# A change to a kernel

A Trainium2 kernel in raw Bass. Each change is traced through the code before it is run; then its result is given, and at the end why.

## The inputs

The reference program's inputs, by name, type and shape:

~~~text
x: float32 [4, 1024, 256]
ctx_768: float32 [4, 64, 192]
L0_xattn_Wq: float32 [256, 256]
L0_xattn_bq: float32 [256]
L0_xattn_Wk: float32 [192, 256]
L0_xattn_bk: float32 [256]
L0_xattn_Wv: float32 [192, 256]
L0_xattn_bv: float32 [256]
L0_ffn_Wg: float32 [8, 256]
L0_ffn_W1: float32 [8, 256, 1024]
L0_ffn_b1: float32 [8, 1024]
L0_ffn_W2: float32 [8, 1024, 256]
L0_ffn_b2: float32 [8, 256]
~~~

## The kernel

This version passes the check below. Parts that the changes do not touch are left out, as marked.

~~~python
from contextlib import ExitStack
import concourse.bass as bass
from concourse import mybir
P = 128
F32 = mybir.dt.float32
F32R = mybir.dt.float32r
BF16 = mybir.dt.bfloat16
I32 = mybir.dt.int32
ALU = mybir.AluOpType
ACT = mybir.ActivationFunctionType
AX = mybir.AxisListType
EPS = 1e-5
ROUNDER = 12582912.0
TOP_K = 2
CAP_RATIO = 1.05
def upto(value):
    return max(value, 0) if isinstance(value, int) else value
def xattn_moe(nc, x, ctx, Wq, bq, Wk, bk, Wv, bv, Wg, W1, b1, W2, b2, out):
    B, S, D = x.shape
    T = B * S
    KEYS, CD = ctx.shape[1:]
    E, _, H = W1.shape
    C = int(round(TOP_K * T * CAP_RATIO / E))
    TILES = T // P
    PAIRS = TILES // 2
    PB = PAIRS // B
    KD = D // P
    HC = H // P
    CR = CD - P
    ST = -(-C // P)
    UT = 3
    UE = ST // UT
    LAST = (C - (ST - 1) * P + 1) // 2 * 2
    SLOTS = ST * P
    MOST = SLOTS + C - 1 - ((ST - 1) * P + LAST)
    UNITS = E * UE
    BODY = 2 * UE
    ROW = D + E
    NT = E * ST
    KG = KEYS + E + 1
    XW = ROW + 1
    XR = 8
    STEPS = PAIRS + 5
    CH = 8
    EARLY = TILES - CH
    assert TILES == 4 * CH
    CHOICES = TOP_K * E
    CHUNKS = TILES // CH
    BIG = 8192
    HALF_ROW = (P - 1) / (2.0 * P)
    assert (ST - 1) * P + LAST <= MOST < SLOTS and CHOICES * TILES == 512 and CHOICES * CH == P and T + P <= BIG
    assert KD == 2 and PB == 4 and ST % UT == 0 and UE == 3 and KEYS == 64 and P < CD <= 2 * P and TILES % 2 == 0
    with ExitStack() as stack:
        def sb(name, shape, dt=F32):
            return stack.enter_context(nc.sbuf_tensor(name, shape, dt))
        def sem(name):
            return stack.enter_context(nc.semaphore(name))
        rows_dram = nc.dram_tensor("rows_scratch", (T + P, ROW), F32).ap()
        bank = [stack.enter_context(nc.psum_tensor(f"bank{i}", [P, 512], F32)) for i in range(8)]
# ... lines 60 to 62 left out
        ident = sb("ident", [P, P])
        zeros = sb("zeros", [P, ROW])
        b1_sb = sb("b1_sb", [E * HC, P])
        b1T = sb("b1T", [P, E * HC])
# ... lines 67 to 73 left out
        trash_gelu = sb("trash_gelu", [P, 1])
        gathered = sb("gathered", [P, 3, UT, ROW])
        early = ExitStack()
        def tmp(name, shape, dt=F32):
            return early.enter_context(nc.sbuf_tensor(name, shape, dt))
# ... lines 79 to 86 left out
        before = tmp("before", [P, P], BF16)
# ... lines 88 to 95 left out
        wk_sb = tmp("wk_sb", [P, 2, D])
        wv_sb = tmp("wv_sb", [P, 2, ROW])
        ctx_sb = tmp("ctx_sb", [P, 2, CD])
        ctxT = tmp("ctxT", [P, 2, B * KEYS])
# ... lines 100 to 104 left out
        bv_wide = tmp("bv_wide", [P, KD, P])
        bv_sb = tmp("bv_sb", [P, ROW])
        wqT = tmp("wqT", [P, KD, D])
        wvT = tmp("wvT", [P, KD, CD])
        keyT = tmp("keyT", [P, KD, B * KEYS])
        a_raw = tmp("a_raw", [P, KD, B * KEYS])
        a_sb = tmp("a_sb", [P, KD, B, KG])
        c_sb = tmp("c_sb", [P, B * KEYS])
        v_sb = tmp("v_sb", [P, B, 2, ROW])
        wg_sb = tmp("wg_sb", [E, D])
        wg_mean = tmp("wg_mean", [E, 2])
# ... lines 116 to 128 left out
        pT = tmp("pT", [P, 2, P])
        x1 = tmp("x1", [P, 2, 2, ROW])
        stat2 = tmp("stat2", [P, 2, 2, 6])
        mv2 = tmp("mv2", [P, 2, 2, 2])
# ... lines 133 to 135 left out
        shift2 = tmp("shift2", [P, 2, 2])
        rows = tmp("rows", [P, 4, 2, ROW])
        gmax = tmp("gmax", [P, 2, 4])
        gsub = tmp("gsub", [P, TILES, E])
# ... lines 140 to 167 left out
        h_f32 = sb("h_f32", [P, 3, UT * P])
        h_hi = [sb(f"h_hi{i}", [P, HC, UT * P], F32R) for i in range(2)]
        h_lo = [sb(f"h_lo{i}", [P, HC, UT * P], F32R) for i in range(2)]
        y_sum = sb("y_sum", [P, UT, D])
        y_out = sb("y_out", [P, UT, D])
        ctx_in, wk_in, wq_in, wv_in = sem("ctx_in"), sem("wk_in"), sem("wq_in"), sem("wv_in")
        bq_in, b1_in, wg_in = sem("bq_in"), sem("b1_in"), sem("wg_in")
        consts, routing_consts = sem("consts"), sem("routing_consts")
        zeroed = sem("zeroed")
        filled = sem("filled")
        prep_pe = sem("prep_pe")
        ctxT_copied, ctxT_doubled, wqT_copied, key_made = sem("ctxT_copied"), sem("ctxT_doubled"), sem("wqT_copied"), sem("key_made")
        wg_centred, small_copied, bq_wide_made, bv_wide_made = sem("wg_centred"), sem("small_copied"), sem("bq_wide_made"), sem("bv_wide_made")
        a_copied, c_copied, a_centred = sem("a_copied"), sem("c_copied"), sem("a_centred")
        wvT_copied, vg_copied, values_zeroed, values_made = sem("wvT_copied"), sem("vg_copied"), sem("values_zeroed"), sem("values_made")
        pool_waits, act_waits, dve_waits, pe_waits = sem("pool_waits"), sem("act_waits"), sem("dve_waits"), sem("pe_waits")
        x_in = [sem(f"x_in{i}") for i in range(XR)]
        xT_made, xT_copied, scores_made, scores_read = sem("xT_made"), sem("xT_copied"), sem("scores_made"), sem("scores_read")
        xg_copied = sem("xg_copied")
        ssq_made, var1_made, rstd1_made = sem("ssq_made"), sem("var1_made"), sem("rstd1_made")
        score_scaled = sem("score_scaled")
        probs_made, pT_made, pT_copied, att_made = sem("probs_made"), sem("pT_made"), sem("pT_copied"), sem("att_made")
        pinv_made, x1_made, stats2_made, mv2_made = sem("pinv_made"), sem("x1_made"), sem("stats2_made"), sem("mv2_made")
        var2_made, rstd2_made, shift2_made = sem("var2_made"), sem("rstd2_made"), sem("shift2_made")
        rows0_made, rows1_made = sem("rows0_made"), sem("rows1_made")
        x1_stored = [sem(f"x1_stored{i}") for i in range(2)]
        rows_stored = [sem(f"rows_stored{i}") for i in range(2)]
        gmax_made, gsub_made, gexp_made, gsum_made, ginv_made, rows_gated = (
            sem("gmax_made"), sem("gsub_made"), sem("gexp_made"), sem("gsum_made"), sem("ginv_made"),
            sem("rows_gated"))
        route = sem("route")
        same_choice_made = sem("same_choice_made")
        counts_made, counts_copied, place_made = sem("counts_made"), sem("counts_copied"), sem("place_made")
        iota_scaled = sem("iota_scaled")
        token_rows_made = sem("token_rows_made")
        tile_hot_made, hot_made, hot_free = sem("tile_hot_made"), sem("hot_made"), sem("hot_free")
        table_made, slots_ready = sem("table_made"), sem("slots_ready")
        w1_in, w2_in = sem("w1_in"), sem("w2_in")
        b2_in = [sem("b2_in0"), sem("b2_in1")]
        w1_hi_made, w1_lo_made, w2_hi_made, w2_lo_made = sem("w1_hi_made"), sem("w1_lo_made"), sem("w2_hi_made"), sem("w2_lo_made")
        rows_in = [sem(f"rows_in{i}") for i in range(3)]
        first_in = [sem(f"first_in{i}") for i in range(UT)]
        gelu_loaded = sem("gelu_loaded")
        unit_token_made, gate_copied = sem("unit_token_made"), sem("gate_copied")
        turned, in_hi_made, in_lo_made = sem("turned"), sem("in_hi_made"), sem("in_lo_made")
        up_made, gelu_made, h_hi_made, h_lo_made = sem("up_made"), sem("gelu_made"), sem("h_hi_made"), sem("h_lo_made")
        down_made, y_summed, y_ready, y_added = sem("down_made"), sem("y_summed"), sem("y_ready"), sem("y_added")
        x_pairs = x.rearrange("b s d -> (b s) d").rearrange("(n t p) d -> n p t d", t=2, p=P)
        out_pairs = out[0:T, :].rearrange("(n t p) d -> n p t d", t=2, p=P)
        rows_batches = rows_dram[0:T, :].rearrange("(n t p) d -> n p t d", t=4, p=P)
        w1_view = W1.rearrange("e (k p) h -> e p k h", p=P)
        w2_view = W2.rearrange("e (c p) d -> e p c d", p=P)
        def one(view, i):
            if isinstance(i, int):
                return view[i]
            names = "abc"[:len(view.shape) - 1]
            return view[bass.ds(i, 1)].rearrange(f"o {' '.join(names)} -> (o {names[0]}) {' '.join(names[1:])}")
        def cols(ap, start, size):
            return ap[:, start:start + size] if isinstance(start, int) else ap[:, bass.ds(start, size)]
        def due(s, lag):
            return 0 <= s - lag < PAIRS
        def batch_due(s):
            return s >= 6 and s % 2 == 0
        def routing_due(s, lag):
            chunk, rest = divmod(s - 9 - lag, CH // 2)
            return chunk if rest == 0 and 0 <= chunk < CHUNKS - 1 else None
        def steps_of_part3(eng, step):
            with eng.Fori(0, UNITS // BODY - 1) as it:
                for u in range(BODY):
                    step(it, u, False)
            for u in range(BODY):
                step(UNITS // BODY - 1, u, True)
        def tile_rows(u, j):
            return LAST if u % UE == UE - 1 and j == UT - 1 else P
        def token_rows(u, j):
            return C - (ST - 1) * P if u % UE == UE - 1 and j == UT - 1 else P
        def unit_cols(u):
            return (UT - 1) * P + tile_rows(u, UT - 1)
# ... lines 246 to 250 left out
        def _(sp):
            def load_x(pair, ring):
                sp.dma_start(x_sb[:, ring, :, 0:D], x_pairs[pair]).then_inc(x_in[ring], 16)
# ... lines 254 to 265 left out
            sp.dma_start(wv_sb[0:CR, 1, 0:D], Wv[P:CD, :]).then_inc(wv_in, 16)
            sp.dma_start(bv_sb[:, 0:D], bv.rearrange("(o d) -> o d", o=1).to_broadcast([P, D])).then_inc(wv_in, 16)
            sp.wait_ge(zeroed, 1)
            quarter = P // 4
            for i, stored in enumerate(x1_stored + rows_stored):
                sp.dma_start(rows_dram[T + i * quarter:T + (i + 1) * quarter, :], zeros[0:quarter, :]).then_inc(stored, 16)
            def load_w1(e):
                sp.dma_start(w1_raw[:], one(w1_view, e)).then_inc(w1_in, 16)
            def load_w2(e):
                sp.dma_start(w2_raw[:], one(w2_view, e)).then_inc(w2_in, 16)
            def load_b2(e, ring):
                sp.dma_start(b2_wide[:, ring], (b2[e:e + 1] if isinstance(e, int) else b2[bass.ds(e, 1)]).to_broadcast([P, D])).then_inc(b2_in[ring], 16)
# ... lines 278 to 286 left out
                sp.dma_start(out_pairs[pair], x1[:, pair % 2, :, 0:D]).then_inc(x1_stored[pair % 2], 16)
            def step3(it, u, last):
                e = 2 * it + u // UE
                if last and u >= UE:
                    return
                if u % UE == 0:
                    sp.wait_ge(w1_hi_made, 4 * e + 4)
                    sp.wait_ge(w1_lo_made, 4 * e + 4)
                    load_w1(e + 1)
                    sp.wait_ge(w2_hi_made, 4 * e + 4)
                    sp.wait_ge(w2_lo_made, 4 * e + 4)
                    load_w2(e + 1)
                    sp.wait_ge(y_summed, UT * UE * e + UT)
                    load_b2(e + 1, (u // UE + 1) % 2)
            sp.wait_ge(rows_in[1], 16 * UT)
            steps_of_part3(sp, step3)
            sp.wait_ge(y_added, 16 * (UT * UNITS + UT))
        @block.gpsimd
        def _(pool):
            n = 0
            def const(ins):
                nonlocal n
                n += 1
                ins.then_inc(consts, 1)
            small = dict(allow_small_or_imprecise_dtypes=True)
            pool.sem_inc(rows0_made, 1)
            pool.wait_ge(zeroed, 2)
            for start, stop in ((0, 48), (48, 96), (96, P)):
                pool.dma_start(out[T + start:T + stop, :], zeros[start:stop, 0:D]).then_inc(y_added, 16)
            const(pool.affine_select(out=ident[:], in_=ones[:], compare_op=ALU.is_equal, fill=0.0, base=0, pattern=[[-1, P]], channel_multiplier=1))
            const(pool.memset(minus_half[:], -0.5))
            const(pool.memset(a_sb[:, :, :, KG - 1:KG], -float(D) ** -1.5))
            pool.memset(v_sb[:], 0.0).then_inc(values_zeroed, 1)
            const(pool.memset(gathered[:], 0.0))
            pool.wait_ge(consts, n)
            def routing_constants(part):
                if part == 0:
                    pool.iota(expert_no[:, 0], [[0, TILES], [ST, E]], base=-NT, channel_multiplier=0, **small).then_inc(filled, 1)
                    pool.iota(expert_no[:, 1], [[0, TILES], [-ST, E]], base=NT + 1, channel_multiplier=0, **small).then_inc(filled, 1)
                    pool.iota(row0[:], [[0, 1]], base=0, channel_multiplier=1, **small).then_inc(routing_consts, 1)
                if part == 1:
                    pool.wait_ge(filled, 2)
                    pool.tensor_scalar(first_slot[:, 0], expert_no[:, 0], 1.0, -HALF_ROW, ALU.mult, ALU.add).then_inc(routing_consts, 1)
                    pool.tensor_scalar(first_slot[:, 1], expert_no[:, 1], 1.0, HALF_ROW - (C - 1.0) / P, ALU.mult, ALU.add).then_inc(routing_consts, 1)
                if part == 2:
                    pool.iota(iota_odd[:], [[2, P], [0, CH]], base=1 - P, channel_multiplier=0, **small).then_inc(routing_consts, 1)
                    pool.iota(trash[:], [[0, 1]], base=T - BIG, channel_multiplier=1, **small).then_inc(routing_consts, 1)
                if part == 3:
                    pool.iota(iota_tile[:, 0], [[1, NT], [0, CH]], base=-NT, channel_multiplier=0, **small).then_inc(routing_consts, 1)
                    pool.iota(iota_tile[:, 1], [[-1, NT], [0, CH]], base=NT + 1, channel_multiplier=0, **small).then_inc(routing_consts, 1)
                if part == 4:
                    pool.iota(tile_no[:, 0], [[1, TILES]], base=-3 * BIG // P, channel_multiplier=0, **small).then_inc(routing_consts, 1)
                    pool.iota(tile_no[:, 1], [[1, TILES]], base=-2 * BIG // P, channel_multiplier=0, **small).then_inc(routing_consts, 1)
                    pool.memset(ones_bf[:], 1.0).then_inc(routing_consts, 1)
                    pool.memset(before[:], 1.0 / P).then_inc(filled, 1)
                if part == 5:
                    pool.wait_ge(filled, 3)
                    pool.affine_select(out=before[:], in_=before[:], compare_op=ALU.is_gt, fill=0.0, base=0, pattern=[[1, P]], channel_multiplier=-1).then_inc(routing_consts, 1)
                if part in (6, 7):
                    k = part - 6
                    pool.wait_ge(same_choice_made, 1)
                    pool.tensor_scalar(later[:].rearrange("p (c k t e) -> p c k t e", c=CHUNKS, k=TOP_K, t=CH)[:, :, k], same_choice[:, k].rearrange("p (c t e) -> p c t e", c=1, t=1).to_broadcast([P, CHUNKS, CH, E]), 1.0 / P, None, ALU.mult).then_inc(filled, 1)
                if part == 8:
                    pool.wait_ge(filled, 5)
                    pool.affine_select(out=later[:], in_=later[:], compare_op=ALU.is_gt, fill=0.0, base=0, pattern=[[CH * E, CHUNKS], [CH * E, TOP_K], [1, CH * E]], channel_multiplier=-1).then_inc(routing_consts, 1)
            def step1(s):
                if s < 9:
                    routing_constants(s)
                if due(s, 1):
# ... lines 356 to 358 left out
                    if p > 1:
                        pool.wait_ge(scores_read, p - 1)
                    pool.tensor_scalar(var1[:, r], ssq[:, r], 1.0, EPS, ALU.mult, ALU.add).then_inc(var1_made, 1)
                    pool.wait_ge(var1_made, p + 1)
                    pool.tensor_tensor(rstd1[:, r], var1[:, r], minus_half[:], ALU.pow).then_inc(rstd1_made, 1)
                if due(s, 4):
# ... lines 365 to 367 left out
                    pool.wait_ge(rows1_made, p)
                    pool.tensor_scalar(var2[:, r], mv2[:, r, :, 1], 1.0, EPS, ALU.mult, ALU.add)
                    pool.tensor_scalar(nmean2[:, r], mv2[:, r, :, 0], -1.0, 0.0, ALU.mult, ALU.add).then_inc(var2_made, 1)
                    pool.wait_ge(var2_made, p + 1)
                    pool.tensor_tensor(rstd2[:, r], var2[:, r], minus_half[:], ALU.pow).then_inc(rstd2_made, 1)
# ... lines 373 to 375 left out
                    pool.wait_ge(rows_stored[ring // 2], 16 * (p // 4 + 1))
                    pool.tensor_scalar(rows[:, ring, 0], x1[:, r, 0], rstd2[:, r, 0:1], shift2[:, r, 0:1], ALU.mult, ALU.add).then_inc(rows0_made, 1)
            for s in range(STEPS):
                step1(s)
            def unit_tokens(it, u):
                unit, index = BODY * it + u, u % BODY
                pool.tensor_copy(unit_token[:, index], cols(slot_token, UT * unit, UT)).then_inc(unit_token_made, 1)
            def gather(it, u, j):
                ring, index, n_rows = u % 3, u % BODY, tile_rows(u, j)
                if j == 0:
                    pool.wait_ge(unit_token_made, BODY * it + u + 1)
                    pool.sem_inc(pool_waits, 1)
                pool.indirect_dma_start(
                    gathered[0:n_rows, ring, j, :], None, rows_dram[:, :],
                    bass.IndirectOffsetOnAxis(ap=unit_token[0:n_rows, index, j:j + 1], axis=0),
                ).then_inc(rows_in[ring], 16)
# ... lines 392 to 405 left out
            def step3(it, u, last):
# ... lines 407 to 412 left out
                for j in range(UT):
# ... lines 414 to 419 left out
                    pool.indirect_dma_start(
                        out[:, :], bass.IndirectOffsetOnAxis(ap=unit_token[0:n_rows, u, j:j + 1], axis=0),
                        y_out[0:n_rows, j, :], None, compute_op=ALU.add,
                    ).then_inc(y_added, 16)
            steps_of_part3(pool, step3)
        @block.scalar
        def _(act):
# ... lines 427 to 430 left out
            def w1_high(e, par, b):
                w1h, raw = (a[:].rearrange("p k (b h) -> p (k b) h", b=2) for a in (w1_hi[par], w1_raw))
                act.copy(w1h[:, b], raw[:, b]).then_inc(w1_hi_made, 1)
            def w2_high(e, par, b):
                w2h, raw = (a[:].rearrange("p (b c) d -> p b (c d)", b=4) for a in (w2_hi[par], w2_raw))
                act.copy(w2h[:, b], raw[:, b]).then_inc(w2_hi_made, 1)
            def token_rows(chunk):
                for k in range(TOP_K):
                    act.wait_ge(tile_hot_made, 2 * chunk + k + 1)
                    act.wait_ge(hot_free, 2 * chunk + k + 1)
                    act.activation(tokens_hot[:, k, 0], tile_hot[:, k], ACT.Copy, scale=row0[:]).then_inc(token_rows_made, 1)
            def copy_counts(chunk):
                act.wait_ge(counts_made, chunk + 1)
                act.copy(tile_counts[:, P * chunk:P * (chunk + 1)], ps_count).then_inc(counts_copied, 1)
            def gate_exp(batch):
                act.wait_ge(gsub_made, batch)
                cut = slice(4 * (batch - 1), 4 * batch)
                act.activation(gexp[:, cut], gsub[:, cut], ACT.Exp).then_inc(gexp_made, 1)
            def store_rows(batch):
                act.wait_ge(rows_gated, batch)
                first = 2 * (batch - 1) % 4
                act.dma_start(rows_batches[batch - 1], rows[:, first:first + 2].rearrange("p n t d -> p (n t) d")).then_inc(rows_stored[first // 2], 16)
            def step1(s):
# ... lines 454 to 459 left out
                if due(s, 1):
                    p = s - 1
                    act.wait_ge(scores_made, p + 1)
                    act.copy(x_sb[:, p % XR, :, D:XW], ps_score[p % 2][:, 0:2 * KG].rearrange("p (t c) -> p t c", t=2)[:, :, KEYS:KG]).then_inc(xg_copied, 1)
                if due(s, 0):
                    act.wait_ge(xT_made, s + 1)
# ... lines 466 to 468 left out
                if due(s, 1):
# ... lines 470 to 473 left out
                    for t in range(2):
                        ins = act.activation(squares[:, p % 2, t], x_sb[:, p % XR, t, 0:D], ACT.Square, scale=float(D) ** -0.5, bias=x_sb[:, p % XR, t, ROW:XW], accum_out=ssq[:, p % 2, t:t + 1])
                    ins.then_inc(ssq_made, 1)
                if due(s, 2):
# ... lines 478 to 514 left out
            def input_high(it, u):
                unit, N = BODY * it + u, unit_cols(u)
                for k in range(KD):
                    act.wait_ge(turned, unit + 1)
                    act.wait_ge(up_made, upto(HC * (unit - 1) + 1))
                    act.copy(in_hi[u % 2][:, k, 0:N], ps_turn[k][:, 0:N]).then_inc(in_hi_made, 1)
            def gelu(it, u, c):
                unit, N = BODY * it + u, unit_cols(u)
                e, chunk = 2 * it + u // UE, HC * u + c
                n = HC * unit + c
                act.wait_ge(up_made, n + 2)
                act.wait_ge(h_lo_made, upto(n - 2))
                act.sem_inc(act_waits, 1)
                act.activation(h_f32[:, chunk % 3, 0:N], ps_up[chunk % 3][:, 0:N], ACT.Gelu, bias=cols(b1T, HC * e + c, 1)).then_inc(gelu_made, 1)
# ... lines 529 to 533 left out
            def scale(it, u, j):
                unit, m = BODY * it + u, tile_rows(u, j)
                act.wait_ge(y_added, 16 * (UT * unit + j + 1))
                act.wait_ge(y_summed, UT * (unit + 1) + j + 1)
                act.sem_inc(act_waits, 1)
                act.activation(y_out[0:m, j], y_sum[0:m, j], ACT.Copy, scale=gate_of[0:m, u % 3, j:j + 1]).then_inc(y_ready, 1)
# ... lines 540 to 563 left out
        def _(dve):
# ... lines 565 to 571 left out
            dve.wait_ge(consts, 1)
            dve.tensor_reduce(same_choice[:], ident[:].rearrange("p (k t e) -> p k e t", k=TOP_K, t=CH), AX.X, ALU.add).then_inc(same_choice_made, 1)
            dve.wait_ge(prep_pe, 1)
            dve.tensor_copy(ctxT[:, 0, :], bank[0][:, 0:B * KEYS]).then_inc(ctxT_copied, 1)
# ... lines 576 to 581 left out
            dve.wait_ge(wg_in, 16)
            dve.tensor_reduce(wg_mean[:, 0:1], wg_sb[:], AX.X, ALU.add).then_inc(wg_centred, 1)
            dve.wait_ge(wg_centred, 1)
            dve.tensor_scalar(wg_mean[:, 1:2], wg_mean[:, 0:1], 1.0 / D, None, ALU.mult).then_inc(wg_centred, 1)
# ... lines 586 to 589 left out
            for k in range(KD):
                dve.tensor_scalar(keyT[:, k], bank[2][:, k * D:(k + 1) * D], bk_sb[:, k:k + 1], float(D) ** -0.5, ALU.add, ALU.mult).then_inc(key_made, 1)
            dve.wait_ge(prep_pe, 4)
            dve.tensor_copy(b1T[:], bank[0][:, 0:E * HC]).then_inc(small_copied, 1)
            g_ps = bank[0][:, E * HC:E * HC + KD * E]
            dve.tensor_copy(wgT[:], g_ps.rearrange("p (k e) -> p k e", k=KD)).then_inc(small_copied, 1)
            dve.tensor_copy(a_sb[:, :, :, KEYS:KEYS + E], g_ps.rearrange("p (k o e) -> p k o e", k=KD, o=1).to_broadcast([P, KD, B, E])).then_inc(small_copied, 1)
            dve.wait_ge(prep_pe, 5)
            dve.tensor_copy(a_raw[:], bank[5][:].rearrange("p (k i) -> p k i", k=KD)).then_inc(a_copied, 1)
            dve.wait_ge(prep_pe, 6)
            dve.tensor_copy(c_sb[:], bank[6][:, 0:B * KEYS]).then_inc(c_copied, 1)
            dve.wait_ge(prep_pe, 7)
            dve.wait_ge(a_copied, 1)
            for k in range(KD):
                dve.tensor_tensor(a_sb[:, k, :, 0:KEYS], a_raw[:, k].rearrange("p (b i) -> p b i", b=B), bank[7][:, 0:B * KEYS].rearrange("p (b i) -> p b i", b=B), ALU.subtract).then_inc(a_centred, 1)
            dve.wait_ge(prep_pe, 8)
            dve.tensor_copy(wvT[:], bank[3][:, 0:KD * CD].rearrange("p (k i) -> p k i", k=KD)).then_inc(wvT_copied, 1)
            dve.wait_ge(wv_in, 64)
            for k in range(KD):
                dve.tensor_scalar(bv_wide[:, k, :], ones[:], bv_col[:, k:k + 1], None, ALU.mult).then_inc(bv_wide_made, 1)
            def value_gates():
                dve.wait_ge(prep_pe, 9)
                dve.tensor_copy(wv_sb[:, 0, D:ROW], bank[4][:, 0:E]).then_inc(vg_copied, 1)
                dve.tensor_copy(wv_sb[0:CR, 1, D:ROW], bank[4][0:CR, E:2 * E]).then_inc(vg_copied, 1)
                dve.tensor_copy(bv_sb[:, D:ROW], bank[4][:, 2 * E:3 * E]).then_inc(vg_copied, 1)
            def values(b):
                dve.wait_ge(prep_pe, 10 + b)
                dve.wait_ge(vg_copied, 3)
                dve.wait_ge(values_zeroed, 1)
                for t in range(2):
                    half = slice(t * KEYS, (t + 1) * KEYS)
                    dve.tensor_tensor(v_sb[half, b, t], bank[5 + b % 3][half, 0:ROW], bv_sb[half], ALU.add).then_inc(values_made, 1)
            value_gates()
            for b in range(B):
                values(b)
            n = 0
            def then(ins, meanwhile=lambda: None):
                nonlocal n
                n += 1
                ins.then_inc(route, 1)
                meanwhile()
                dve.wait_ge(route, n)
            def by_chunk(ap, c0, c1):
                return ap[:, CH * c0:CH * c1].rearrange("p (c t) e -> p c t e", t=CH)
            def by_row(ap, c0, c1):
                return ap[:, CH * c0:CH * c1].rearrange("p (c t) e -> p c (t e)", t=CH)
            def wide(ap):
                return ap.rearrange("p c (t o) -> p c t o", o=1).to_broadcast([*ap.shape, E])
            def choose_first(c0, c1, meanwhile=lambda: None):
                first, starts = choice[:, c0:c1, 0], by_chunk(first_slot[:, 0], c0, c1)
                then(dve.scalar_tensor_tensor(out=by_row(same, c0, c1), in0=by_row(gsub, c0, c1), scalar=0.0, in1=by_row(first_slot[:, 0], c0, c1), op0=ALU.is_equal, op1=ALU.mult))
                then(dve.tensor_reduce(first, by_chunk(same, c0, c1), AX.X, ALU.min))
                then(dve.tensor_tensor(hot[:, c0:c1, 0], starts, wide(first), ALU.is_equal), meanwhile)
                then(dve.scalar_tensor_tensor(out=by_row(rest, c0, c1), in0=hot[:, c0:c1, 0].rearrange("p c t e -> p c (t e)"), scalar=-2.0, in1=by_row(gexp, c0, c1), op0=ALU.mult, op1=ALU.add))
            def choose_second(c0, c1, meanwhile=lambda: None):
                some, left, most = by_chunk(same, c0, c1), by_chunk(rest, c0, c1), best[:, c0:c1]
                second, starts = choice[:, c0:c1, 1], by_chunk(first_slot[:, 1], c0, c1)
                then(dve.tensor_reduce(most, left, AX.X, ALU.max))
                then(dve.tensor_tensor(some, left, wide(most), ALU.is_equal), meanwhile)
                then(dve.tensor_tensor(some, some, starts, ALU.mult))
                then(dve.tensor_reduce(second, some, AX.X, ALU.max))
                then(dve.tensor_tensor(hot[:, c0:c1, 1], starts, wide(second), ALU.is_equal))
            def slots(c0, c1, meanwhile=lambda: None):
                def flat(ap):
                    return ap[:, c0:c1].rearrange("p c k t -> p (c k t)")
                dve.wait_ge(place_made, c1)
                then(dve.tensor_tensor(picked[:, c0:c1].rearrange("p c k t e -> p (c k t e)"), ps_place[:, P * c0:P * c1], hot[:, c0:c1].rearrange("p c k t e -> p (c k t e)"), ALU.mult), meanwhile)
                then(dve.tensor_reduce(count[:, c0:c1].rearrange("p c k t -> p (c k) t"), picked[:, c0:c1].rearrange("p c k t e -> p (c k) t e"), AX.X, ALU.add))
                then(dve.scalar_tensor_tensor(out=flat(slot), in0=flat(count), scalar=float(MOST) / P, in1=flat(choice), op0=ALU.min, op1=ALU.add))
                then(dve.tensor_scalar(flat(tile_of), flat(slot), ROUNDER, -ROUNDER, ALU.add, ALU.add))
                then(dve.tensor_tensor(flat(slot_lo), flat(slot), flat(tile_of), ALU.subtract))
            def of_chunk(row, chunk, size):
                return over(row[:, CH * chunk:CH * (chunk + 1)], size)
            def over(row, size):
                return row.rearrange("p (o n) -> p o n", o=1).to_broadcast([P, size, CH])
            def tile_ones(chunk, k):
                dve.wait_ge(hot_free, 2 * chunk + k + 1)
                dve.tensor_tensor(tile_hot[:, k], iota_tile[:, k], over(tile_of[:, chunk, k], NT), ALU.is_equal).then_inc(tile_hot_made, 1)
            def slot_ones(chunk, k):
                dve.tensor_tensor(slot_hot[:, k], iota_slot[:, k], over(slot_lo[:, chunk, k], P), ALU.is_equal)
            def tile_numbers(chunk, k):
                dve.wait_ge(tile_hot_made, 2 * chunk + k + 1)
                dve.tensor_tensor(tokens_hot[:, k, 1], tile_hot[:, k], of_chunk(tile_no[:, k], chunk, NT), ALU.mult).then_inc(hot_made, 1)
            def one_hots(chunk, k):
                tile_ones(chunk, k)
                slot_ones(chunk, k)
                tile_numbers(chunk, k)
            def gate_max(batch, logits):
                r = batch % 2
                dve.tensor_reduce(gmax[:, r], logits, AX.X, ALU.max).then_inc(gmax_made, 1)
            def gate_sub(batch, logits):
                r, cut = batch % 2, slice(4 * (batch - 1), 4 * batch)
                dve.wait_ge(gmax_made, batch)
                dve.tensor_tensor(gsub[:, cut], logits, gmax[:, r].rearrange("p (t o) -> p t o", o=1).to_broadcast([P, 4, E]), ALU.subtract).then_inc(gsub_made, 1)
            def gate_sum(batch):
                dve.wait_ge(gexp_made, batch)
                dve.tensor_reduce(gsum[:, batch % 2], gexp[:, 4 * (batch - 1):4 * batch], AX.X, ALU.add).then_inc(gsum_made, 1)
            def gate_inverse(batch):
                dve.wait_ge(gsum_made, batch)
                dve.reciprocal(ginv[:, batch % 2], gsum[:, batch % 2]).then_inc(ginv_made, 1)
            def gate_rows(batch):
                first = 2 * (batch - 1) % 4
                dve.wait_ge(ginv_made, batch)
                inv = ginv[:, batch % 2].rearrange("p (t o) -> p t o", o=1).to_broadcast([P, 4, E])
                dve.tensor_tensor(rows[:, first:first + 2, :, D:ROW].rearrange("p n t e -> p (n t) e"), gexp[:, 4 * (batch - 1):4 * batch], inv, ALU.mult).then_inc(rows_gated, 1)
            def gate_logits(batch):
                first = 2 * (batch - 1) % 4
                return rows[:, first:first + 2, :, D:ROW].rearrange("p n t e -> p (n t) e")
            def step1(s):
                if due(s, 4):
# ... lines 700 to 708 left out
                    for t in range(2):
                        ins = dve.scalar_tensor_tensor(out=x1[:, r, t], in0=ps_att[t][:, 0:ROW], scalar=pinv[:, r, t:t + 1],
                                                       in1=x_sb[:, p % XR, t, 0:ROW], op0=ALU.mult, op1=ALU.add)
                    ins.then_inc(x1_made, 1)
                if due(s, 3):
# ... lines 714 to 716 left out
                if due(s, 2):
                    p = s - 2
                    r = p % 2
                    dve.wait_ge(scores_made, p + 1)
                    dve.wait_ge(rstd1_made, p + 1)
                    if p > 1:
                        dve.wait_ge(probs_made, p - 1)
                    for t in range(2):
                        ins = dve.scalar_tensor_tensor(out=score[:, r, t], in0=ps_score[r][:, t * KG:t * KG + KEYS], scalar=rstd1[:, r, t:t + 1],
                                                       in1=c_sb[:, KEYS * (p // PB):KEYS * (p // PB + 1)], op0=ALU.mult, op1=ALU.add)
                    ins.then_inc(scores_read, 1)
                if due(s, 4):
                    p = s - 4
                    dve.wait_ge(x1_made, p + 1)
                    for t in range(2):
                        ins = dve.bn_stats(stat2[:, p % 2, t], x1[:, p % 2, t, 0:D])
                    ins.then_inc(stats2_made, 1)
                if due(s, 2):
                    p = s - 2
                    dve.wait_ge(scores_read, p + 1)
                    dve.tensor_reduce(nmax[:, p % 2], score[:, p % 2], AX.X, ALU.max, negate=True).then_inc(score_scaled, 1)
                batch = s // 2 - 2
                if batch_due(s):
                    dve.wait_ge(rows0_made, 2 * batch + 1)
                    dve.wait_ge(rows1_made, 2 * batch + 1)
                    gate_max(batch, gate_logits(batch))
                if due(s, 4):
                    p = s - 4
                    dve.wait_ge(stats2_made, p + 1)
                    for t in range(2):
                        ins = dve.bn_aggr(mv2[:, p % 2, t], stat2[:, p % 2, t])
                    ins.then_inc(mv2_made, 1)
                if batch_due(s):
                    gate_sub(batch, gate_logits(batch))
                if routing_due(s, 0) is not None:
                    chunk = routing_due(s, 0)
                    if chunk == 0:
                        dve.wait_ge(routing_consts, 12)
                        dve.wait_ge(iota_scaled, TOP_K)
                    dve.wait_ge(gexp_made, 2 * chunk + 2)
                    choose_first(chunk, chunk + 1)
                    choose_second(chunk, chunk + 1)
                    routed.append(n)
                if routing_due(s, 1) is not None:
                    chunk = routing_due(s, 1)
                    slots(chunk, chunk + 1)
                    one_hots(chunk, 0)
                if routing_due(s, 2) is not None:
                    one_hots(routing_due(s, 2), 1)
                if batch_due(s):
                    gate_sum(batch)
                    gate_inverse(batch)
                    gate_rows(batch)
            for s in range(STEPS):
                step1(s)
            choose_first(CHUNKS - 1, CHUNKS)
            choose_second(CHUNKS - 1, CHUNKS)
            routed.append(n)
            slots(CHUNKS - 1, CHUNKS)
            for k in range(TOP_K):
                one_hots(CHUNKS - 1, k)
            def w1_low(e, par, b):
                w1h, w1l, raw = (a[:].rearrange("p k (b h) -> p (k b) h", b=2) for a in (w1_hi[par], w1_lo[par], w1_raw))
                dve.wait_ge(w1_hi_made, 4 * e + b + 1)
                dve.tensor_tensor(w1l[:, b], raw[:, b], w1h[:, b].bitcast(F32), ALU.subtract).then_inc(w1_lo_made, 1)
            def w2_low(e, par, b):
                w2h, w2l, raw = (a[:].rearrange("p (b c) d -> p b (c d)", b=4) for a in (w2_hi[par], w2_lo[par], w2_raw))
                dve.wait_ge(w2_hi_made, 4 * e + b + 1)
                dve.tensor_tensor(w2l[:, b], raw[:, b], w2h[:, b].bitcast(F32), ALU.subtract).then_inc(w2_lo_made, 1)
# ... lines 786 to 788 left out
            then(dve.tensor_copy(table[:].rearrange("p k a c -> p (k a c)"), ps_table[:, 0:4 * NT]))
            then(dve.scalar_tensor_tensor(out=table0[:], in0=table[:, :, 1], scalar=float(P), in1=table[:, :, 0], op0=ALU.mult, op1=ALU.add))
            then(dve.scalar_tensor_tensor(out=table1[:], in0=table0[:, 0], scalar=trash[:], in1=table0[:, 1], op0=ALU.min, op1=ALU.min))
            dve.tensor_scalar(slot_token[:], table1[:], BIG - 1, None, ALU.bitwise_and).then_inc(slots_ready, 1)
            for b in range(4):
                w2_low(0, 0, b)
            def input_low(it, u):
                unit, N, ring = BODY * it + u, unit_cols(u), u % 3
                e = 2 * it + u // UE
                for k in range(KD):
                    dve.wait_ge(in_hi_made, KD * unit + k + 1)
                    dve.tensor_tensor(in_lo[u % 2][:, k, 0:N], ps_turn[k][:, 0:N], in_hi[u % 2][:, k, 0:N].bitcast(F32), ALU.subtract).then_inc(in_lo_made, 1)
                gate = gathered[:, ring, :, D + e:D + e + 1] if isinstance(e, int) else gathered[:, ring, :, bass.ds(D + e, 1)]
                dve.wait_ge(y_ready, upto(UT * (unit - 2) + 1))
                dve.tensor_copy(gate_of[:, ring], gate.rearrange("p j o -> p (j o)")).then_inc(gate_copied, 1)
            def hidden_high(it, u, c):
                unit, N, chunk = BODY * it + u, unit_cols(u), HC * u + c
                dve.wait_ge(gelu_made, HC * unit + c + 1)
                dve.tensor_copy(h_hi[u % 2][:, c, 0:N], h_f32[:, chunk % 3, 0:N]).then_inc(h_hi_made, 1)
            def hidden_low(it, u, c):
                unit, N, chunk = BODY * it + u, unit_cols(u), HC * u + c
                dve.wait_ge(h_hi_made, HC * unit + c + 1)
                dve.tensor_tensor(h_lo[u % 2][:, c, 0:N], h_f32[:, chunk % 3, 0:N], h_hi[u % 2][:, c, 0:N].bitcast(F32), ALU.subtract).then_inc(h_lo_made, 1)
            def add_bias(it, u, j):
                unit, par, m = BODY * it + u, (u // UE) % 2, tile_rows(u, j)
                tile = UT * unit + j
                if u % UE == 0 and j == 0:
                    dve.wait_ge(b2_in[par], 16 * (it + 1))
                dve.wait_ge(down_made, tile + 2)
                dve.wait_ge(y_ready, tile + 1)
                dve.tensor_tensor(y_sum[0:m, j], ps_y[j][0:m, 0:D], b2_wide[0:m, par], ALU.add).then_inc(y_summed, 1)
            input_low(0, 0)
            for c in range(HC):
# ... lines 822 to 853 left out
        def _(pe):
# ... lines 855 to 870 left out
            for h in range(KD):
                to = bank[2][:, h * D:h * D + B * KEYS]
                pe.matmul(to, wk_sb[:, 0, h * P:(h + 1) * P], ctxT[:, 0, :], start=True, stop=False)
                ins = pe.matmul(to, wk_sb[0:CR, 1, h * P:(h + 1) * P], ctxT[0:CR, 1, :], start=False, stop=True)
            ins.then_inc(prep_pe, 1)
            pe.wait_ge(b1_in, 16)
# ... lines 877 to 885 left out
                    ins = pe.matmul(bank[5][:, i * D:(i + 1) * D], wqT[:, h, i * P:(i + 1) * P], keyT[:, h, :], start=(h == 0), stop=(h == KD - 1))
            ins.then_inc(prep_pe, 1)
            pe.wait_ge(bq_wide_made, KD)
            for h in range(KD):
                ins = pe.matmul(bank[6][:, 0:B * KEYS], bq_wide[:, h, :], keyT[:, h, :], start=(h == 0), stop=(h == KD - 1))
            ins.then_inc(prep_pe, 1)
            pe.wait_ge(a_copied, 1)
            for k in range(KD):
                ins = pe.matmul(bank[7][:, 0:B * KEYS], mean_w[:], a_raw[:, k, :], start=(k == 0), stop=(k == KD - 1))
            ins.then_inc(prep_pe, 1)
            pe.wait_ge(wv_in, 64)
            for h in range(KD):
                pe.transpose(bank[3][:, h * CD:h * CD + P], wv_sb[:, 0, h * P:(h + 1) * P], ident[:])
                ins = pe.transpose(bank[3][:, h * CD + P:(h + 1) * CD], wv_sb[0:CR, 1, h * P:(h + 1) * P], ident[0:CR, 0:CR])
            ins.then_inc(prep_pe, 1)
            def value_gates():
                pe.wait_ge(wvT_copied, 1)
                pe.wait_ge(bv_wide_made, KD)
                for h in range(KD):
                    pe.matmul(bank[4][:, 0:E], wvT[:, h, 0:P], wgT[:, h, :], start=(h == 0), stop=(h == KD - 1))
                for h in range(KD):
                    pe.matmul(bank[4][0:CR, E:2 * E], wvT[:, h, P:CD], wgT[:, h, :], start=(h == 0), stop=(h == KD - 1))
                for h in range(KD):
                    ins = pe.matmul(bank[4][:, 2 * E:3 * E], bv_wide[:, h, :], wgT[:, h, :], start=(h == 0), stop=(h == KD - 1))
                ins.then_inc(prep_pe, 1)
            def values(b):
                if b == 0:
                    pe.wait_ge(vg_copied, 3)
                    pe.wait_ge(ctxT_doubled, 2)
                    pe.wait_ge(c_copied, 1)
                    pe.wait_ge(a_centred, KD)
                if b == 3:
                    pe.wait_ge(values_made, 2)
                to = bank[5 + b % 3][:, 0:ROW]
                pe.matmul(to, ctxT_twice[:, 0, b].rearrange("p o k -> p (o k)"), wv_sb[:, 0, :], start=True, stop=False)
                pe.matmul(to, ctxT_twice[0:CR, 1, b].rearrange("p o k -> p (o k)"), wv_sb[0:CR, 1, :], start=False, stop=True).then_inc(prep_pe, 1)
            value_gates()
            for b in range(B):
                values(b)
            def keep_warm(n):
                for _ in range(n):
                    pe.matmul(ps_zeros, zeros_bf[:, 0:P], zeros_bf[:, 0:2 * P], start=True, stop=True)
            def step1(s):
                if due(s, 1):
                    p = s - 1
                    if p == 0:
                        pe.wait_ge(a_centred, KD)
                    pe.wait_ge(xT_copied, p + 1)
                    if p > 1:
                        pe.wait_ge(scores_read, p - 1)
                        pe.wait_ge(xg_copied, p - 1)
                    if p == 1:
                        pe.wait_ge(values_made, 2 * B)
                    for t in range(2):
                        for k in range(KD):
                            ins = pe.matmul(ps_score[p % 2][:, t * KG:(t + 1) * KG], xT[:, p % 2, k, t * P:(t + 1) * P],
                                            a_sb[:, k, p // PB], start=(k == 0), stop=(k == KD - 1))
                    ins.then_inc(scores_made, 1)
                if due(s, 3):
                    p = s - 3
                    pe.wait_ge(probs_made, p + 1)
                    pe.wait_ge(pT_copied, p)
                    pe.transpose(ps_pT, prob[:, p % 2].rearrange("p t k -> p (t k)"), ident[:]).then_inc(pT_made, 1)
                if due(s, 0):
                    pe.wait_ge(x_in[s % XR], 16 * (s // XR + 1))
                    pe.wait_ge(xT_copied, s)
                    for k in range(KD):
                        for t in range(2):
                            at = k * 2 * P + t * P
                            ins = pe.transpose(ps_xT[:, at:at + P], x_sb[:, s % XR, t, k * P:(k + 1) * P], ident[:])
                    ins.then_inc(xT_made, 1)
                if due(s, 3):
                    p = s - 3
                    pe.wait_ge(pT_copied, p + 1)
                    pe.wait_ge(x1_made, p)
                    for t in range(2):
                        ins = pe.matmul(ps_att[t][:, 0:ROW], pT[:, p % 2, :], v_sb[:, p // PB, t], start=True, stop=True)
                    ins.then_inc(att_made, 1)
                if routing_due(s, 2) is not None:
                    add_to_table(routing_due(s, 2), 0)
                if routing_due(s, 3) is not None:
                    add_to_table(routing_due(s, 3), 1)
                if routing_due(s, 0) is not None:
                    place_tiles(routing_due(s, 0))
                if s == 2:
                    pe.matmul(ps_place[:], zeros_bf[:, 0:P], zeros_bf[:], start=True, stop=False, skip_group_check=True)
                    pe.matmul(ps_table[:, 0:4 * NT], zeros_bf[:, 0:P], zeros_bf[:, 0:4 * NT], start=True, stop=False, skip_group_check=True)
                if 4 <= s < PAIRS:
                    keep_warm(7)
            def rank_in_tile(c0, c1):
                pe.matmul(ps_place[:, P * c0:P * c1], before[:], hot[:, c0:c1].rearrange("p c k t e -> p (c k t e)"), start=False, stop=False, skip_group_check=True)
            def count_tiles(chunk):
                return pe.matmul(ps_count, hot[:, chunk].rearrange("p k t e -> p (k t e)"), ones_bf[:], start=True, stop=True)
            def add_earlier(chunk):
                return pe.matmul(ps_place[:, P * chunk:], tile_counts[:, P * chunk:P * (chunk + 1)], later[:, 0:P * (CHUNKS - chunk)], start=False, stop=False, skip_group_check=True)
            def add_to_table(chunk, k):
                tokens = tokens_hot[:, k].rearrange("p a c n -> p n (a c)")
                pe.wait_ge(hot_made, 2 * chunk + k + 1)
                pe.wait_ge(token_rows_made, 2 * chunk + k + 1)
                for n in range(CH):
                    ins = pe.matmul(ps_table[:, 2 * k * NT:2 * (k + 1) * NT], slot_hot[:, k, :, n], tokens[:, n], start=False, stop=False, skip_group_check=True)
                ins.then_inc(hot_free, 1)
            def place_tiles(chunk):
                pe.wait_ge(route, routed[chunk])
                if chunk:
                    pe.wait_ge(counts_copied, chunk)
                count_tiles(chunk).then_inc(counts_made, 1)
                rank_in_tile(chunk, chunk + 1)
                pe.wait_ge(counts_copied, chunk + 1)
                add_earlier(chunk).then_inc(place_made, 1)
            pe.wait_ge(small_copied, 3)
            for s in range(STEPS):
                step1(s)
            place_tiles(CHUNKS - 1)
            keep_warm(12)
            for k in range(TOP_K):
                add_to_table(CHUNKS - 1, k)
            pe.matmul(ps_table[:, 0:4 * NT], zeros_bf[:, 0:P], zeros_bf[:, 0:4 * NT], start=False, stop=True, skip_group_check=True).then_inc(table_made, 1)
            def turn(it, u):
                unit, ring = BODY * it + u, u % 3
                pe.wait_ge(rows_in[ring], 16 * UT * (2 * it + u // 3 + (ring > 0)))
                pe.wait_ge(in_lo_made, KD * unit)
                for k in range(KD):
                    for j in range(UT):
                        m = tile_rows(u, j)
                        ins = pe.transpose(ps_turn[k][:, j * P:j * P + m], gathered[0:m, ring, j, k * P:(k + 1) * P], ident[0:m, 0:m])
                ins.then_inc(turned, 1)
            def up(it, u, c):
# ... lines 1014 to 1017 left out
                chunk, cut = HC * u + c, slice(c * P, (c + 1) * P)
                to = ps_up[chunk % 3][:, 0:N]
                pe.wait_ge(gelu_made, upto(HC * unit + c - 2))
                for k in range(KD):
                    hi, lo = in_hi[u % 2][:, k, 0:N], in_lo[u % 2][:, k, 0:N]
                    if c == 0:
                        pe.wait_ge(in_hi_made, KD * unit + k + 1)
                    pe.matmul(to, w1_hi[par][:, k, cut], hi, start=(k == 0), stop=False)
                    pe.matmul(to, w1_lo[par][:, k, cut], hi, start=False, stop=False)
                    if c == 0:
                        pe.wait_ge(in_lo_made, KD * unit + k + 1)
                    ins = pe.matmul(to, w1_hi[par][:, k, cut], lo, start=False, stop=(k == KD - 1))
                ins.then_inc(up_made, 1)
            def down(it, u, part):
# ... lines 1032 to 1035 left out
                for q in range(UT * part, UT * (part + 1)):
                    j, c = q // HC, q % HC
                    m = tile_rows(u, j)
                    to = ps_y[j][0:m, 0:D]
                    if c == 0:
                        pe.wait_ge(y_summed, UT * unit + j + 1)
                    if j == 0:
                        pe.wait_ge(h_lo_made, HC * unit + c + 1)
                    hi, lo = (h[u % 2][:, c, j * P:j * P + m] for h in (h_hi, h_lo))
                    pe.matmul(to, hi, w2_hi[par][:, c, :], start=(c == 0), stop=False)
                    pe.matmul(to, hi, w2_lo[par][:, c, :], start=False, stop=False)
                    ins = pe.matmul(to, lo, w2_hi[par][:, c, :], start=False, stop=(c == HC - 1))
                    if c == HC - 1:
                        ins.then_inc(down_made, 1)
# ... lines 1050 to 1062 left out
            def step3(it, u, last):
                for c in range(HC):
                    if not last or u + 1 < BODY:
                        up(it, u + 1, c)
                    if c == HC // 2 and (not last or u + 2 < BODY):
                        turn(it, u + 2)
                    down(it, u, c)
            steps_of_part3(pe, step3)
_INS = ["x", "ctx_768", "L0_xattn_Wq", "L0_xattn_bq", "L0_xattn_Wk", "L0_xattn_bk", "L0_xattn_Wv", "L0_xattn_bv",
        "L0_ffn_Wg", "L0_ffn_W1", "L0_ffn_b1", "L0_ffn_W2", "L0_ffn_b2"]
def kernel(**inputs):
# ... lines 1074 to 1079 left out
    for name in _INS:
        a = _np.ascontiguousarray(inputs[name])
        arrays[f"in_{name}_dram"] = a
        args.append(nc.dram_tensor(f"in_{name}_dram", a.shape, _mybir.dt.from_np(a.dtype), kind="ExternalInput").ap())
    B, S, D = inputs["x"].shape
    args.append(nc.dram_tensor("out_0_dram", (B * S + P, D), _mybir.dt.float32, kind="ExternalOutput").ap())
# ... lines 1086 to 1089 left out
~~~

## The check

Each version is built for the chip and then run in the instruction-level simulator with its race detector on. The run must end, and the outputs must be finite and agree with the reference within bounds. A version can fail by a data race, a semaphore race, a deadlock, NaN or inf, wrong values, a read of memory that it has not written, or a refusal by the build. The simulator fills memory that was never written with NaN and refuses most reads of bytes that still belong to an earlier tile.

## Change 1, to the kernel above

~~~diff
--- before.py
+++ after.py
@@ -618,10 +618,7 @@
                 dve.wait_ge(values_zeroed, 1)
                 for t in range(2):
                     half = slice(t * KEYS, (t + 1) * KEYS)
-                    dve.tensor_tensor(v_sb[half, b, t], bank[5 + b % 3][half, 0:ROW], bv_sb[half], ALU.add).then_inc(values_made, 1)
-            value_gates()
-            for b in range(B):
-                values(b)
+                    dve.tensor_tensor(v_sb[half, b, t], bank[5 + 2 * (b % 2)][half, 0:ROW], bv_sb[half], ALU.add).then_inc(values_made, 1)
             n = 0
             def then(ins, meanwhile=lambda: None):
                 nonlocal n
@@ -748,6 +745,10 @@
                     ins.then_inc(mv2_made, 1)
                 if batch_due(s):
                     gate_sub(batch, gate_logits(batch))
+                if s == 0:
+                    value_gates()
+                if 1 <= s <= B:
+                    values(s - 1)
                 if routing_due(s, 0) is not None:
                     chunk = routing_due(s, 0)
                     if chunk == 0:
@@ -914,14 +915,11 @@
                     pe.wait_ge(ctxT_doubled, 2)
                     pe.wait_ge(c_copied, 1)
                     pe.wait_ge(a_centred, KD)
-                if b == 3:
-                    pe.wait_ge(values_made, 2)
-                to = bank[5 + b % 3][:, 0:ROW]
+                if b > 1:
+                    pe.wait_ge(values_made, 2 * (b - 1))
+                to = bank[5 + 2 * (b % 2)][:, 0:ROW]
                 pe.matmul(to, ctxT_twice[:, 0, b].rearrange("p o k -> p (o k)"), wv_sb[:, 0, :], start=True, stop=False)
                 pe.matmul(to, ctxT_twice[0:CR, 1, b].rearrange("p o k -> p (o k)"), wv_sb[0:CR, 1, :], start=False, stop=True).then_inc(prep_pe, 1)
-            value_gates()
-            for b in range(B):
-                values(b)
             def keep_warm(n):
                 for _ in range(n):
                     pe.matmul(ps_zeros, zeros_bf[:, 0:P], zeros_bf[:, 0:2 * P], start=True, stop=True)
@@ -934,8 +932,6 @@
                     if p > 1:
                         pe.wait_ge(scores_read, p - 1)
                         pe.wait_ge(xg_copied, p - 1)
-                    if p == 1:
-                        pe.wait_ge(values_made, 2 * B)
                     for t in range(2):
                         for k in range(KD):
                             ins = pe.matmul(ps_score[p % 2][:, t * KG:(t + 1) * KG], xT[:, p % 2, k, t * P:(t + 1) * P],
@@ -958,6 +954,7 @@
                     p = s - 3
                     pe.wait_ge(pT_copied, p + 1)
                     pe.wait_ge(x1_made, p)
+                    pe.wait_ge(values_made, 2 * (p // PB + 1))
                     for t in range(2):
                         ins = pe.matmul(ps_att[t][:, 0:ROW], pT[:, p % 2, :], v_sb[:, p // PB, t], start=True, stop=True)
                     ins.then_inc(att_made, 1)
@@ -967,7 +964,12 @@
                     add_to_table(routing_due(s, 3), 1)
                 if routing_due(s, 0) is not None:
                     place_tiles(routing_due(s, 0))
-                if s == 2:
+                if s == 0:
+                    value_gates()
+                if 1 <= s <= B:
+                    values(s - 1)
+                if s == B + 1:
+                    pe.wait_ge(values_made, 2 * B)
                     pe.matmul(ps_place[:], zeros_bf[:, 0:P], zeros_bf[:], start=True, stop=False, skip_group_check=True)
                     pe.matmul(ps_table[:, 0:4 * NT], zeros_bf[:, 0:P], zeros_bf[:, 0:4 * NT], start=True, stop=False, skip_group_check=True)
                 if 4 <= s < PAIRS:
~~~

### Trace

1. The hunks, in order.
- DVE `values(b)`: the PSUM source becomes `bank[5 + 2 * (b % 2)]`. The calls before `step1` are removed.
- DVE `step1`: `value_gates()` runs at s=0 and `values(s - 1)` at s=1..4, after `gate_sub`.
- PE `values(b)`: same bank change. The `b == 3` wait becomes `values_made >= 2 * (b - 1)` for b>1. The calls before `step1` are removed.
- PE scores: the `p == 1` wait on `values_made` is removed.
- PE attention: a wait `values_made >= 2 * (p // PB + 1)` is added.
- PE end of step: `value_gates()` at s=0 and `values` at s=1..4. The start matmuls of `ps_place` and `ps_table` move from s=2 to s=5, behind `values_made >= 8`.

2. Sizes. `CHOICES * CH == P` with CH=8 gives E=8. TILES is 32, PAIRS 16, and PB=4 gives B=4. So s=1..B covers b=0..3 exactly once on each engine, and B+1 is 5. No buffer grows. The nested functions are still defined above their new calls.

3. Do the banks agree on the two engines? Both evaluate `5 + 2 * (b % 2)`, giving 5, 7, 5, 7. `prep_pe` stands at 8 after the wv transposes, 9 after the gates and 10..13 after values 0..3. DVE waits for 9 and `10 + b`. The counts match.

4. Does PE overwrite a bank before DVE has read it? For b=2, bank 5 was read by values(0), whose two increments bring `values_made` to 2, and PE waits for 2. For b=3, bank 7 was read by values(1), increments 3 and 4, and PE waits for 4. DVE is the sole incrementer and the waits are threshold waits on its ordered updates. Before b=0, bank 5 held the A product: `pe.wait_ge(a_copied, 1)` precedes it. Before b=1, bank 7 was read by the two subtractions: values(0) waits `a_centred >= KD`. Reuse is ordered.

5. Does attention read `v_sb` in time? For p=0 at s=3 the wait is 2, met by values(0). For p=3 it is still 2. For p=4 at s=7 it is 4, for p=8 at s=11 it is 6, and for p=15 at s=18 it is 8. The matmul reads `v_sb[:, p // PB, t]`, while values(2) writes `v_sb[half, 2, t]`: another index, so the concurrent accesses at s=3 and s=4 do not touch. The unwritten halves hold Pool's zeros, and DVE waits `values_zeroed` before its increments, so the PE wait carries that order too.

6. Are the value inputs right? DVE fills `wv_sb[..., D:ROW]` and `bv_sb[:, D:ROW]` at s=0 after `prep_pe` 9. PE values(0) waits `vg_copied >= 3`, and values 1..3 follow it on PE. The same DVE queue reads `bv_sb` only after its own `dve.wait_ge(vg_copied, 3)`. That explicit wait matters, because the Trainium skill's VectorE page says the drain does not make a same-engine read after write safe. It is present.

7. Is there a cycle? PE s=0: transposes, then gates, which wait `wvT_copied` and `bv_wide_made`, both before DVE's loop. DVE s=0: gates. PE s=1: scores of p=0 need ACT's `xT_copied` 1, then values(0) needs `vg_copied` 3 from DVE s=0. DVE s=1 waits `prep_pe` 10, supplied. PE s=2: scores p=1, transposes, values(1). DVE s=2: scores p=0, `nmax`, then values(1).
PE s=3: scores p=2 need `scores_read` 1, from DVE s=2. The p=0 transpose needs probabilities that depend on `score_scaled`, issued by DVE before its values(1). Attention needs `values_made` 2 from DVE s=1. values(2) then follows on PE, and DVE meets it at the end of s=3. PE s=4: values(3) needs 4, from DVE s=2.
DVE s=4: x1 of p=0 needs `att_made` from PE s=3, then values(3) needs `prep_pe` 13 from the end of PE s=4. PE s=4's attention for p=1 needs `x1_made` 1, which DVE issues ahead of values(3). PE s=5 needs 8, from DVE s=4. No cycle appears in the printed lines. The omitted DVE lines of `step1` at lags 3 and 4 are unchanged.

8. Does the delayed start of `ps_place` and `ps_table` come too late? `routing_due(s, 0)` is first non-None at s=9, where `rank_in_tile` writes `ps_place`. `add_to_table(0, 0)` first runs at s=11. Both follow s=5. If these tensors occupy banks 5 and 7, the wait for 8 means every value read there is over before the clear. `keep_warm` begins at s=4, ahead of the clear. Its matmuls use `start=True`, and the Trainium skill's PSUM page says such a matmul clears bits over the whole bank. It already alternated with the accumulations at s>=9 in the passing version, so its target cannot be a bank whose accumulated bits must survive. At s=4 it cannot hit a live accumulation there either.

9. What did the early value block protect for `step1`? Before, all PE steps followed `wvT_copied`, `vg_copied`, `c_copied` and `a_centred`. Now the s=0 transposes into `ps_xT` precede the first of them, and the p=0 scores precede `vg_copied` and `c_copied`. So `ps_xT` in banks 3, 4, 6 or 7, or `ps_score[0]` in 4, would collide with DVE reads of the prep results. The bank aliases are among the omitted lines, so this cannot be settled.
Bank 0 is covered by `small_copied >= 3` and bank 5 by `a_copied`. A safe mapping therefore exists.

10. The removed `p == 1` wait: `ps_score[1]` is first written at s=2. By then PE has passed values(0), hence `vg_copied`, `c_copied` and `a_centred`, so banks 3, 4, 6 and 7 are free of prep readers. Only bank 5 (values(0) possibly still being read) or bank 7 could collide with it. Skipping bank 6 in the new ring fits a live step tensor in 6, with 5 and 7 reserved until s=5. The `ps_pT` and `ps_att` writes at s=3 are in the same position: safe anywhere except 5 and 7. No printed line puts them there.

11. Weighing. Counts, bank reuse, `v_sb` ordering and progress all close. The riskiest new access is PE's clear of `ps_place` and `ps_table`, closed by `pe.wait_ge(values_made, 2 * B)` at s=5. The remaining exposure is the unseen mapping of `ps_xT` and `ps_score`, where a wrong bank would be a data race. The printed lines show no such overlap, so the forecast is that the version passes.

Verdict before the run: it passes the check (chance of passing: 80 in 100).

### Result

The version failed with a data race.

~~~text
RaceCondition: Single-core race (core 0)
READ(a_sb) without proper synchronization with prior op WRITE(a_sb) which is Pool instruction #11, but this READ is only synchronized with Pool instructions through #9.
Prior Instruction I-200 :  PL Memset out=[dt.float32@a_sb_set+72:[[584, 128], [73, 8]]] mode=Const constant=3112173568  update:S[consts]++1
Current Instruction I-4185 :  PE Matmult wait:S[xT_copied]>=1 out=[dt.float32@bank1_set:[[512, 128], [1, 73]]] in=[dt.float32@a_sb_set:[[584, 128], [1, 73]], dt.float32@xT_set:[[1024, 128], [1, 128]]] start_tensor_calc=True stop_tensor_calc=False tile_size=(128, 128) tile_position=(0, 0) 
~~~

## Trying a fix

The READ is the PE `Matmult` of the scores at p=0 into bank1. The prior WRITE, Pool #11, is the `memset` of `a_sb[:, :, :, KG - 1:KG]`: offset 72 is KG - 1 with KG = 64 + 8 + 1. `a_centred` and `small_copied` cover only columns 0 to 71, which DVE writes. Before the change, PE `values(3)` waited for `values_made` 2; DVE had waited on `values_zeroed`, incremented by a Pool instruction behind that memset. Moving the value block into `step1` puts the p=0 scores before any such wait. A repair must order PE behind the memset. The `p == 0` wait is its first reader; `consts` reaches 4 with Pool's four `const` calls, so waiting for 4 counts them all. The zeros of `v_sb` remain covered by attention's `values_made` wait.

~~~diff
--- before.py
+++ after.py
@@ -928,4 +928,5 @@
                     p = s - 1
                     if p == 0:
+                        pe.wait_ge(consts, 4)
                         pe.wait_ge(a_centred, KD)
                     pe.wait_ge(xT_copied, p + 1)
~~~

PE reads column 72 only after all four `const` instructions, and later score matmuls follow on the same queue. The printed Pool lines reach `consts` 4 without waiting on any `step1` work, so the wait adds no cycle there. No buffer or other count changes. The remaining risk is a second race hidden behind this one, likely through an omitted bank alias such as `ps_score[1]`, `ps_pT` or `ps_att`; it lowers the chance only moderately. Chance of passing: 83 in 100.

The patched version passed the check.

The run confirms that PE lacked an order behind Pool's memset, and that the added wait supplies it; the patched version was not run on a chip. It cures the fault and keeps the moved value block. Waiting for 4 also holds the p=0 scores behind the memsets of `v_sb` and `gathered`, which they do not read, so that overlap is given up; the third increment of `consts` already belongs to the memset of `a_sb`. The first reader of column 72 is the score matmul behind the `p == 0` wait, not the wait itself.

## Why change 1 failed

The rule comes from the message: a reader must be ordered behind the instruction that wrote its operand. A chain of waits is enough, as before the change, when the order passed from Pool through `values_zeroed` to DVE and through `values_made` to PE.

The Trainium skill's overview calls unsynchronised access between engines a real hazard, so a run on the chip could go wrong: a late memset would give PE stale values. How often is not known.

The trace in hindsight. Step 9 went wrong. It asked what the early value block protected, then listed "`wvT_copied`, `vg_copied`, `c_copied` and `a_centred`" and left out `values_made`, with `values_zeroed` behind it. It considered only PSUM banks. Step 10 likewise tested the removed `p == 1` wait only for PSUM. Step 11 then called the clear of `ps_place` and `ps_table` the riskiest new access and the bank mapping of `ps_xT` and `ps_score` the remaining exposure, while the read of `a_sb` was exposed as well.

No step asked who writes every column of `a_sb`, although the score matmul takes `a_sb[:, k, p // PB]` whole. Step 5 saw that `values_made` carries Pool's order, but applied it only to `v_sb`. The patched version names Pool's semaphore directly at that reader.

Step 9's open question is partly answered: the message shows the p=0 scores going to `bank1`, so they do not land in bank 4.

To carry over. When work that carried a wait is moved behind a reader, list every writer of each operand of that reader, column by column, and find the wait or the chain of waits that orders each. A removed or moved wait may have ordered a third engine's write through another engine's semaphore.
